# A change to a kernel

A Trainium2 kernel in raw Bass. Each change is traced through the code before it is run; then its result is given, and at the end why.

## The inputs

From the reference program:

~~~python
kernel_name = 'mk_macaron_d4_jaxref_r8_278f67'
~~~

The reference program's inputs, by name, type and shape:

~~~text
L0_attn_x: float32 [1, 2048, 128]
L0_attn_Wq: float32 [128, 1024]
L0_attn_Wk: float32 [128, 256]
L0_attn_Wv: float32 [128, 256]
L0_attn_Wconv: float32 [1536, 4]
L0_attn_Wa: float32 [128, 16]
L0_attn_Walpha: float32 [128, 16]
L0_attn_Wb: float32 [128, 4]
L0_attn_A_log: float32 [16]
L0_attn_dt_bias: float32 [16]
L0_attn_norm_w: float32 [64]
L0_attn_Wo: float32 [1024, 128]
L0_ffn_router_w: float32 [8, 128]
L0_ffn_router_b: float32 [8]
L0_ffn_expert_w: float32 [8, 128, 128]
L0_ffn_expert_b: float32 [8, 128]
L1_attn_W_in: float32 [128, 384]
L1_attn_b_in: float32 [384]
L1_attn_W_out: float32 [128, 128]
L1_attn_b_out: float32 [128]
L1_ffn_rw1: float32 [128, 128]
L1_ffn_rb1: float32 [128]
L1_ffn_rw2: float32 [128, 8]
L1_ffn_rb2: float32 [8]
L1_ffn_we1: float32 [8, 128, 512]
L1_ffn_be1: float32 [8, 512]
L1_ffn_we2: float32 [8, 512, 128]
L1_ffn_be2: float32 [8, 128]
L2_attn_guidance_trajectories: float32 [64, 128]
L2_ffn_router_gate: float32 [8, 128]
L2_ffn_w_gate: float32 [8, 512, 128]
L2_ffn_router_up: float32 [8, 128]
L2_ffn_w_up: float32 [8, 512, 128]
L2_ffn_router_down: float32 [8, 512]
L2_ffn_w_down: float32 [8, 128, 512]
L3_attn_a: float32 [128]
L3_attn_b: float32 [128]
L3_attn_w_out: float32 [128, 128]
L3_attn_b_out: float32 [128]
L3_ffn_router_w: float32 [128, 16]
L3_ffn_wg_r: float32 [16, 128, 32]
L3_ffn_wu_r: float32 [16, 128, 32]
L3_ffn_wd_r: float32 [16, 32, 128]
L3_ffn_wg_s: float32 [2, 128, 64]
L3_ffn_wu_s: float32 [2, 128, 64]
L3_ffn_wd_s: float32 [2, 64, 128]
~~~

## The kernel

This version passes the check below. Parts that the changes do not touch are left out, as marked.

~~~python
import numpy as np
import concourse.bass as bass
from concourse import mybir
from contextlib import ExitStack
F32 = mybir.dt.float32
BF16 = mybir.dt.bfloat16
ACT = mybir.ActivationFunctionType
ALU = mybir.AluOpType
AX = mybir.AxisListType
P = 128
D = 128
T = 2048
TB = 512
NB = T // TB
TPB = TB // P
LN_EPS = 1e-5
LEAD = 4
BF16_ONES = 1.0019378662109375
class Counter:
    def __init__(self, sem):
        self.sem, self.start = sem, LEAD
    def at(self, n):
        return n + (self.start + 1)
class Later:
    def __init__(self, counter, by):
        self.counter, self.by, self.sem = counter, by, counter.sem
    def at(self, n):
        return self.counter.at(n + self.by)
class Kit:
    def __init__(self, nc, stack):
        self.nc, self.stack = nc, stack
        self.counters = {n: Counter(stack.enter_context(nc.semaphore(n))) for n in COUNTERS}
        self.stage_tensors = 0
        psum = stack.enter_context(nc.psum_tensor("psum", [P, 8 * TB], F32))
        self.bank = [psum[:, b * TB:(b + 1) * TB] for b in range(8)]
        self.two_banks = [psum[:, b * TB:(b + 2) * TB] for b in (0, 2, 4, 6)]
        self.row_pair = [psum[:, b * TB:(b + 2) * TB] for b in (0, 6)]
    def sbuf(self, name, shape, dtype=F32):
        return self.stack.enter_context(self.nc.sbuf_tensor(name, shape, dtype))
    def counter(self, name):
        return self.counters[name]
# ... lines 42 to 44 left out
    def passed(self, counts):
        for name, n in counts.items():
            self.counters[name].start += n
class Carve:
    def __init__(self, region):
        self.region, self.used = region, 0
    def __call__(self, name, shape, dtype=F32):
        n = int(np.prod(shape[1:])) // (1 if dtype == F32 else 2)
        flat = self.region[0:shape[0], self.used:self.used + n]
        self.used += n
        assert self.used <= self.region.shape[1], name
# ... lines 56 to 60 left out
class Norm:
    def __init__(self, k, st, xn, left=0, apart=False, variance_bank=1, early=False, later=0):
        self.k, self.xn, self.left, self.early = k, xn, left, early
        self.bank1 = k.bank[variance_bank]
        self.square, self.sd = st("ln_square", [P, TB]), st("ln_sd", [P, P])
        self.apart = st("ln_apart", [P, TB]) if apart else None
        self.centred = Later(k.counter("ln_centred"), later)
        self.squared = Later(k.counter("ln_squared"), later)
        self.variance = Later(k.counter("ln_variance"), later)
        self.deviation = Later(k.counter("ln_deviation"), later)
        self.inverted = Later(k.counter("ln_inverted"), later)
        self.spread = Later(k.counter("ln_spread"), later)
        self.normed = Later(k.counter("ln_normed"), later)
        self.copied = k.counter("ln_copied")
# ... lines 75 to 79 left out
    def here(self, n):
        return self.xn[:, bass.ds(n * TB + self.left, TB)]
    def pe_centre(self, pe, n):
        if self.early:
            pe.wait_ge(self.copied.sem, self.copied.at(n - 1))
        else:
            pe.wait_ge(self.normed.sem, self.normed.at(n - 1))
        pe.matmul(self.k.bank[0][:, :], self.k.centre[:, :], self.k.x[:, bass.ts(n, TB)],
                  start=True, stop=True).then_inc(self.centred.sem, 1)
    def act_square(self, act, n):
        act.wait_ge(self.centred.sem, self.centred.at(n))
        act.activation(self.square[:, :], self.k.bank[0][:, :], ACT.Square).then_inc(self.squared.sem, 1)
        copy = act.activation(self.here(n) if self.apart is None else self.apart[:, :], self.k.bank[0][:, :], ACT.Copy)
# ... lines 93 to 109 left out
    def pe_spread(self, pe, n):
        pe.wait_ge(self.inverted.sem, self.inverted.at(n))
        for j in range(TPB):
            mm = pe.matmul(self.bank1[:, j * P:(j + 1) * P], self.k.ident[:, 32 * j:32 * j + 1].to_broadcast([P, P]),
                           self.sd[:, :], start=True, stop=True)
        mm.then_inc(self.spread.sem, 1)
    def dve_norm(self, dve, n, scale=None):
        dve.wait_ge(self.spread.sem, self.spread.at(n))
        here = self.here(n) if self.apart is None else self.xn[:, :]
        centred = here if self.apart is None else self.apart[:, :]
        if scale is None:
            last = dve.tensor_tensor(here, self.bank1[:, :], centred, ALU.mult)
        else:
            last = dve.scalar_tensor_tensor(here, self.bank1[:, :], scale, centred, ALU.mult, ALU.mult)
        last.then_inc(self.normed.sem, 1)
class Route:
    def __init__(self, k, st, name, experts, routers, topk, denominator, rows, bias=None, later=0):
        self.k, self.E, self.R, self.topk, self.denominator, self.bias = k, experts, routers, topk, denominator, bias
        self.rows = rows
        W = self.W = experts * routers
        G = self.G = TPB * routers
        self.logT = k.logT[name]
        self.tok = st(name + "_tok", [P, TPB, W])
        self.top = st(name + "_top", [P, G])
        self.shift = st(name + "_shift", [P, TPB, W])
        self.expo = st(name + "_expo", [P, TPB, W])
        self.score = st(name + "_score", [P, TPB, W])
        self.best = st(name + "_best", [P, G])
        self.chosen = st(name + "_chosen", [P, TPB, W])
        self.sum = st(name + "_sum", [P, 2, G])
        self.comb = st(name + "_comb", [P, TPB, W])
        self.rest = st(name + "_rest", [P, TPB, W])
        self.parts = k.parts[name]
        self.names = [name + "_" + s for s in ("logits", "logits_out", "by_token", "shifted", "exped", "weighed", "turned", "rows")]
        (self.logits, self.logits_out, self.by_token, self.shifted, self.exped, self.weighed,
         self.turned, self.rows_ready) = (Later(k.counter(s), later) for s in self.names)
    def passed(self):
        self.k.passed({n: NB for n in self.names})
    def act_logits_out(self, act, n):
        act.wait_ge(self.logits.sem, self.logits.at(n))
        src = self.k.bank[1][0:self.W, :]
        if self.bias is None:
            act.activation(self.logT[0:self.W, :], src, ACT.Copy).then_inc(self.logits_out.sem, 1)
        else:
            act.activation(self.logT[0:self.W, :], src, ACT.Identity, bias=self.bias).then_inc(self.logits_out.sem, 1)
    def pe_by_token(self, pe, n):
        pe.wait_ge(self.logits_out.sem, self.logits_out.at(n))
        for j in range(TPB):
            mm = pe.transpose(self.k.bank[1][:, j * P:(j + 1) * P], self.logT[:, j * P:(j + 1) * P],
                              self.k.ident[:, :])
# ... lines 160 to 165 left out
    def dve_choose(self, dve, n):
        k, E, G, W, g = self.k, self.E, self.G, self.W, self.by_group
# ... lines 168 to 175 left out
        dve.tensor_tensor(shift, tok, over_e(self.top[:, :]), ALU.subtract).then_inc(self.shifted.sem, 1)
# ... lines 177 to 197 left out
    def dve_weigh(self, dve, n):
        E, G, W, g = self.E, self.G, self.W, self.by_group
# ... lines 200 to 217 left out
        for part in range(3):
            dve.drain()
            dve_src = self.comb if part == 0 else self.rest
            mine3 = self.parts[:, :, part * W:(part + 1) * W]
            last = dve.tensor_copy(mine3, dve_src[:, :, :])
            if part < 2:
                dve.drain()
                dve.tensor_tensor(self.rest[:, :, :], dve_src[:, :, :], mine3, ALU.subtract)
# ... lines 226 to 229 left out
    def pe_turn_back(self, pe, n):
        pe.wait_ge(self.weighed.sem, self.weighed.at(n))
        turned = self.k.bank[1][:, 0:TB // 2].bitcast(BF16)
        for j in range(TPB):
            mm = pe.transpose(turned[:, j * P:(j + 1) * P], self.parts[:, j, :], self.k.ident_bf[:, :])
# ... lines 235 to 239 left out
class Ahead:
    def __init__(self, k, st, stage, w, loaded, xn=None, banks=(1,), later=NB, scratch=None):
        self.k, self.stage, self.w, self.loaded, self.route = k, stage, w, loaded, None
        self.xn = k.xn if xn is None else xn
        self.norm = Norm(k, st, self.xn, variance_bank=banks[0], later=NB, early=(stage == "A1"))
        self.second = Norm(k, st, self.xn, variance_bank=banks[1], later=NB) if len(banks) > 1 else None
        self.scale = w["b"] if stage == "A3" else None
        if stage == "L1":
            self.hidden = (scratch or st)("next_hidden", [P, TB])
            self.r_pre, self.r_hid = Later(k.counter("router_pre"), 0), Later(k.counter("router_hidden"), 0)
            self.route = Route(k, st, "route", 8, 1, 2, "chosen", k.rows, bias=w["rb2"], later=later)
        elif stage == "L2":
            self.route = Route(k, st, "route", 8, 2, 2, "chosen", k.rows, later=later)
        elif stage == "L3":
            self.route = Route(k, st, "wide_route", 16, 1, 2, "chosen+1e-9", k.rows, later=later)
    def pe(self, pe, step, n=0):
        if step == "centre":
            self.norm.pe_centre(pe, n)
# ... lines 258 to 261 left out
        elif self.route is None:
            return
        elif step == "hidden" and self.stage == "L1":
            pe.wait_ge(self.k.loaded, self.loaded)
# ... lines 266 to 270 left out
        elif step == "logits":
            pe.wait_ge(self.k.loaded, self.loaded)
# ... lines 273 to 279 left out
    def act(self, act, step, n=0):
# ... lines 281 to 284 left out
        elif self.route is None:
# ... lines 286 to 295 left out
    def dve(self, dve, step, n=0):
        if step == "invert":
            self.norm.dve_invert(dve, n)
        elif step == "norm":
            self.norm.dve_norm(dve, n, scale=self.scale)
        elif self.route is None:
            return
        elif step == "choose":
# ... lines 304 to 313 stand in the diff
    def block_of(n, more):
        for step in range(steps):
            main(n, step)
            if more > 0:
                route_step(n + 1, step)
            elif route_after:
                route_after(step)
            if more > 1:
                norm_step(n + 2, step)
            elif more == 1 and norm_after:
                norm_after(step)
        main(n, steps)
    with eng.Fori(0, NB - 2) as n:
        block_of(n, 2)
    block_of(NB - 2, 1)
    block_of(NB - 1, 0)
def load_meanwhile(k, block, loads):
    k.loads += len(loads)
    if loads:
        @block.sync
        def _(sp):
# ... lines 335 to 341 stand in the diff
        xn = k.xn
        rows = k.rows
        scaled = st("scaled", [P, 2, TB])
        norm = Norm(k, st, xn, variance_bank=5)
        route = Route(k, st, "route", E, 1, 1, "all", rows, bias=w["router_b"])
        spread, scale, used = (k.counter(x) for x in ("spread", "scaled", "expert_used"))
        y_ready, x_done = k.counter("y_ready"), k.counter("x_done")
        bank_y = k.bank[4]
# ... lines 350 to 355 stand in the diff
                pe.wait_ge(norm.normed.sem, norm.normed.at(n))
                pe.matmul(k.bank[1][0:E, :], w["router"], xn[:, bass.ts(n, TB)],
                          start=True, stop=True).then_inc(route.logits.sem, 1)
            def route_step(n, step):
                if step == 0:
                    logits(n)
                elif step == 1:
                    route.pe_by_token(pe, n)
                elif step == 6:
                    route.pe_turn_back(pe, n)
            def norm_step(n, step):
                if step == 0:
                    norm.pe_centre(pe, n)
                elif step == 2:
                    norm.pe_variance(pe, n)
                elif step == 5:
                    norm.pe_spread(pe, n)
# ... lines 373 to 378 left out
            def expert(n, e):
# ... lines 380 to 387 left out
                pe.matmul(bank_y[:, :], w["expert_w"][:, e, :], scaled[:, e % 2, :],
                          start=(e == 0), stop=False).then_inc(used.sem, 1)
                if e == E - 1:
                    for part in range(3):
                        mm = pe.matmul(bank_y[:, :], k.expert_b_parts[:, part, :], rows[:, bass.ts(n, TB)],
                                       start=False, stop=(part == 2))
                    mm.then_inc(y_ready.sem, 1)
            def norm_after(step):
# ... lines 396 to 402 stand in the diff
            def route_step(n, step):
                if step == 1:
                    route.act_logits_out(act, n)
                elif step == 3:
                    route.act_exp(act, n)
                elif step == 6:
                    route.act_rows(act, n)
            def norm_step(n, step):
                if step == 0:
                    norm.act_square(act, n)
                elif step == 2:
                    norm.act_deviation(act, n)
            def norm_after(step):
                ahead.act(act, {0: 'square', 2: 'deviation'}.get(step))
            def route_after(step):
                ahead.act(act, {0: 'hidden', 1: 'logits', 4: 'exp', 7: 'rows'}.get(step))
            two_ahead(act, lambda n, e: None, E, route_step, norm_step,
                      norm_after=norm_after if ahead else None, route_after=route_after if ahead else None)
        @block.vector
        def _(dve):
            def route_step(n, step):
                if step == 2:
                    route.dve_choose(dve, n)
                elif step == 3:
                    route.dve_weigh(dve, n)
            def norm_step(n, step):
                if step == 4:
                    norm.dve_invert(dve, n)
                elif step == 6:
                    norm.dve_norm(dve, n)
            def expert(n, e):
# ... lines 434 to 436 left out
                dve.wait_ge(used.sem, used.at(n * E + e - 2))
                dve.tensor_tensor(scaled[:, e % 2, :], xn[:, bass.ts(n, TB)], k.bank[2 + e % 2][:, :],
                                  ALU.mult).then_inc(scale.sem, 1)
            def add_to_x(n):
                dve.wait_ge(y_ready.sem, y_ready.at(n))
                xb = k.x[:, bass.ts(n, TB)]
                dve.scalar_tensor_tensor(xb, bank_y[:, :], 0.5, xb, ALU.mult, ALU.add).then_inc(x_done.sem, 1)
            def norm_after(step):
# ... lines 445 to 451 stand in the diff
    k.passed({"spread": NB * E, "scaled": NB * E, "expert_used": NB * E, "y_ready": NB, "x_done": NB})
def top2_silu_ffn(k, w, loads=(), begun=False, follows=None):
    nc, E, C = k.nc, 8, 4
    with ExitStack() as s:
        st = lambda name, shape, dt=F32: s.enter_context(nc.sbuf_tensor(k.fresh(name), shape, dt))
        xn = k.xn
        rows = k.rows
# ... lines 459 to 468 left out
        block = s.enter_context(nc.Block())
        load_meanwhile(k, block, loads)
        ahead = follows(k, st, later=NB) if follows else None
        @block.tensor
        def _(pe):
            def prepare(n, step):
                if step == 0:
                    norm.pe_centre(pe, n)
# ... lines 477 to 508 left out
            def expert(n, e, nxt):
# ... lines 510 to 516 left out
            for step in range(0 if begun else 8):
# ... lines 518 to 520 left out
            with pe.Fori(0, NB - 1) as n:
                for e in range(E):
                    expert(n, e, True)
                    prepare(n + 1, e)
            for e in range(E):
                expert(NB - 1, e, False)
# ... lines 527 to 534 left out
        def _(act):
# ... lines 536 to 556 left out
            def expert(n, e):
# ... lines 558 to 564 left out
            for step in range(0 if begun else 8):
                prepare(0, step)
            with act.Fori(0, NB - 1) as n:
                for e in range(E):
                    expert(n, e)
                    prepare(n + 1, e)
            for e in range(E):
                expert(NB - 1, e)
# ... lines 573 to 578 left out
        def _(dve):
# ... lines 580 to 587 left out
            def expert(n, e):
# ... lines 589 to 599 left out
            for step in range(0 if begun else 8):
                prepare(0, step)
            with dve.Fori(0, NB - 1) as n:
                for e in range(E):
                    expert(n, e)
                    prepare(n + 1, e)
            for e in range(E):
                expert(NB - 1, e)
# ... lines 608 to 618 left out
def top2_linear_ffn(k, w, loads=(), begun=False, follows=None):
    nc, E, C = k.nc, 8, 4
    with ExitStack() as s:
        st = lambda name, shape, dt=F32: s.enter_context(nc.sbuf_tensor(k.fresh(name), shape, dt))
        xn = k.xn
        rows = k.rows
        down_rows = k.down_rows
# ... lines 626 to 632 left out
        down_route = Route(k, st, "down_route", E, 1, 2, "chosen", down_rows)
# ... lines 634 to 638 left out
        block = s.enter_context(nc.Block())
        load_meanwhile(k, block, loads)
        ahead = follows(k, st, later=0, banks=(1, 2)) if follows else None
# ... lines 642 to 644 left out
        def _(pe):
            def prepare(n, step):
                if step == 0:
                    if n > 1:
                        pe.wait_ge(down_spread_out.sem, down_spread_out.at((n - 3) * E + (E - 1)))
                    norm.pe_centre(pe, n)
# ... lines 651 to 695 left out
            def down(n, e, during):
# ... lines 697 to 703 left out
                pe.matmul(k.bank[0][:, :], k.selector[E][:, e, :], down_rows[:, bass.ts(n, TB)],
# ... lines 705 to 725 left out
            for step in () if begun else (0, 1, 2, 3, 4, 7):
# ... lines 727 to 729 left out
            for n in range(NB):
# ... lines 731 to 745 left out
                for h in range(2 * C):
                    up(n, h)
                    if n == NB - 1 and ahead:
                        if h == 1:
                            pe.wait_ge(scale.sem, scale.at(NB * 2 * E - 1))
                            ahead.second.pe_centre(pe, 1)
# ... lines 752 to 767 left out
        def _(act):
# ... lines 769 to 783 left out
            if not begun:
# ... lines 785 to 828 left out
        def _(dve):
# ... lines 830 to 852 left out
            if not begun:
# ... lines 854 to 903 left out
def shared_routed_ffn(k, w, loads=(), begun=False, follows=None):
    nc, E, C = k.nc, 16, 4
    with ExitStack() as s:
        st = lambda name, shape, dt=F32: s.enter_context(nc.sbuf_tensor(k.fresh(name), shape, dt))
        xn = k.xn
        rows = k.rows
# ... lines 910 to 920 left out
        block = s.enter_context(nc.Block())
        load_meanwhile(k, block, loads)
        ahead = follows(k, st, later=0, banks=(7,)) if follows else None
        @block.tensor
        def _(pe):
            def norm_step(n, step):
                if step == 0:
                    norm.pe_centre(pe, n)
                elif step == 1:
                    norm.pe_variance(pe, n)
                elif step == 3:
                    norm.pe_spread(pe, n)
            def route_step(n, step):
                if step == 0:
                    pe.wait_ge(norm.normed.sem, norm.normed.at(n))
                    pe.matmul(k.bank[1][0:E, :], w["router"], xn[:, bass.ts(n, TB)],
                              start=True, stop=True).then_inc(route.logits.sem, 1)
                elif step == 1:
                    route.pe_by_token(pe, n)
                elif step == 3:
                    route.pe_turn_back(pe, n)
# ... lines 942 to 969 left out
            def norm_after(step):
                ahead.pe(pe, {0: 'centre', 1: 'variance', 3: 'spread'}.get(step))
            two_ahead(pe, chunk, C1, route_step, norm_step, begun=begun,
                      norm_after=norm_after if ahead else None)
        @block.scalar
        def _(act):
            def norm_step(n, step):
                if step == 0:
                    norm.act_square(act, n)
                elif step == 1:
                    norm.act_deviation(act, n)
            def route_step(n, step):
                if step == 0:
                    route.act_logits_out(act, n)
                elif step == 2:
                    route.act_exp(act, n)
                elif step == 4:
                    route.act_rows(act, n)
# ... lines 988 to 994 left out
            def norm_after(step):
                ahead.act(act, {0: 'square', 1: 'deviation'}.get(step))
            two_ahead(act, chunk, C1, route_step, norm_step, begun=begun,
                      norm_after=norm_after if ahead else None)
        @block.vector
        def _(dve):
            def norm_step(n, step):
                if step == 2:
                    norm.dve_invert(dve, n)
                elif step == 4:
                    norm.dve_norm(dve, n)
            def route_step(n, step):
                if step == 1:
                    route.dve_choose(dve, n)
                elif step == 2:
                    route.dve_weigh(dve, n)
# ... lines 1011 to 1030 left out
            def norm_after(step):
                ahead.dve(dve, {2: 'invert', 4: 'norm'}.get(step))
            two_ahead(dve, chunk, C1, route_step, norm_step, begun=begun,
                      norm_after=norm_after if ahead else None)
# ... lines 1035 to 1038 left out
def scan_attention(k, w, begun=False):
# ... lines 1040 to 1048 left out
        block = s.enter_context(nc.Block())
        @block.tensor
        def _(pe):
            def project(n):
                pe.wait_ge(scanned.sem, scanned.at(n))
                pe.wait_ge(x_done.sem, x_done.at(n - 1))
                pe.matmul(k.bank[2][:, :], w["w_out"], y[:, bass.ds(n * TB + 1, TB)],
                          start=True, stop=True).then_inc(y_ready.sem, 1)
            if not begun:
                norm.pe_centre(pe, 0)
                norm.pe_variance(pe, 0)
                norm.pe_spread(pe, 0)
            with pe.Fori(0, NB - 1) as n:
                norm.pe_centre(pe, n + 1)
                norm.pe_variance(pe, n + 1)
                norm.pe_spread(pe, n + 1)
                project(n)
            project(NB - 1)
        @block.scalar
        def _(act):
            act.activation(decay[:, :], w["a"], ACT.Tanh).then_inc(tanh_done.sem, 1)
            act.preload_act_table_set("sqrt_and_others")
            with act.Fori(1 if begun else 0, NB) as n:
                norm.act_square(act, n)
                norm.act_deviation(act, n)
        @block.vector
        def _(dve):
            dve.memset(y[:, 0:1], 0.0)
            dve.wait_ge(tanh_done.sem, tanh_done.at(0))
            if not begun:
                norm.dve_invert(dve, 0)
                norm.dve_norm(dve, 0, scale=w["b"])
            def scan(n):
                dve.drain()
                dve.tensor_tensor_scan(y[:, bass.ds(n * TB + 1, TB)], decay[:, 0:1].to_broadcast([P, TB]),
                                       driven[:, bass.ts(n, TB)], y[:, bass.ds(n * TB, 1)],
                                       ALU.mult, ALU.add).then_inc(scanned.sem, 1)
            def add_to_x(n):
                dve.wait_ge(y_ready.sem, y_ready.at(n))
                xb = k.x[:, bass.ts(n, TB)]
                dve.scalar_tensor_tensor(xb, k.bank[2][:, :], w["b_out"], xb, ALU.add,
                                         ALU.add).then_inc(x_done.sem, 1)
            with dve.Fori(0, NB - 1) as n:
                norm.dve_invert(dve, n + 1)
                scan(n)
                norm.dve_norm(dve, n + 1, scale=w["b"])
                add_to_x(n)
            scan(NB - 1)
            add_to_x(NB - 1)
    norm.passed()
    k.passed({"scan_input": 1, "scanned": NB, "y_ready": NB, "x_done": NB})
def window_attention(k, w):
    nc, G, NT = k.nc, 64, T // P
    V = P + G
    with ExitStack() as s:
# ... lines 1104 to 1124 left out
        block = s.enter_context(nc.Block())
# ... lines 1126 to 1132 left out
        def _(pe):
# ... lines 1134 to 1185 left out
            pe.matmul(k.bank[4][:, 0:G], guide_unit[:, :], k.ident[0:G, 0:G], start=True, stop=True).then_inc(guide_turn.sem, 1)
# ... lines 1187 to 1254 left out
        def _(dve):
# ... lines 1256 to 1279 left out
            def values(b):
                for t in range(TPB):
                    i = tile(b, t)
                    dve.tensor_scalar(parts[:, i, 0:P], parts[:, i, 0:P], weight[:, i:i + 1], None, ALU.mult)
                dve.wait_ge(exped.sem, exped.at(b))
                dve.reciprocal(of(total, b), of(total, b))
                dve.drain()
                dve.scalar_tensor_tensor(of(blend, b), of(total, b), 0.4, parts[:, b * TPB:(b + 1) * TPB, V], ALU.mult, ALU.mult)
                dve.drain()
                for t in range(TPB):
                    i = tile(b, t)
                    last = dve.tensor_scalar(parts[:, i, P:V], parts[:, i, P:V], blend[:, i:i + 1], None, ALU.mult)
                last.then_inc(values_ready.sem, 1)
# ... lines 1293 to 1336 left out
def softmax_attention(k, w, scratch, follows=None):
# ... lines 1338 to 1349 left out
    with ExitStack() as s:
# ... lines 1351 to 1386 left out
        kept, loaded, rows_loaded = ([k.counter(f"{x}_{b}") for b in range(2)] for x in ("qk_kept", "operands_loaded", "rows_loaded"))
# ... lines 1388 to 1396 left out
        def load_row_queries(eng, g):
            for h in range(GH):
                for qp in range(2):
                    for kp in range(2):
                        at = 32 * h + 16 * qp + 8 * kp
                        eng.dma_start(row_q[g % 2][at:at + 8, :], row_parts[qp, :, g * GH + h, :]).then_inc(rows_loaded[g % 2].sem, 16)
        with nc.Block() as block:
            @block.sync
            def _(sp):
                def store_parts(n, j):
                    sp.wait_ge(split.sem, split.at(2 * n + j))
                    for part in range(3):
                        src = parts[:, n % 2, j, part, :]
                        if j == 0:
                            sp.dma_start(q_parts[part, :, n, :, :].rearrange("d h t -> h d t"), src).then_inc(kept[n % 2].sem, 16)
# ... lines 1412 to 1425 left out
                def load_operands(g, parts):
# ... lines 1427 to 1429 left out
                    for qp in parts:
                        r = qp * 3 * HD
                        for kp in range(3):
                            sp.dma_start(q_ops[r + kp * HD:r + (kp + 1) * HD, g % 2, :, :, :].rearrange("d q h t -> d q (h t)"),
                                         q_parts[qp, :, :, heads, :].rearrange("d q h t -> d q (h t)")).then_inc(loaded[g % 2].sem, 16)
                        sp.dma_start(k_ops[r:r + 3 * HD, g % 2, :, :].rearrange("d h t -> d (h t)"),
                                     k_parts[:, :, heads, :].rearrange("k d h t -> (k d) (h t)")).then_inc(loaded[g % 2].sem, 16)
                def load_first_keys(n):
# ... lines 1438 to 1441 left out
                    for qp in range(3):
                        sp.dma_start(k_ops[qp * 3 * HD:(qp + 1) * 3 * HD, 0, :, at],
                                     k_parts[:, :, 0:GH, at].rearrange("k d h t -> (k d) h t")).then_inc(loaded[0].sem, 16)
                def load_first_queries(blocks, here):
                    for qp in range(3):
                        for kp in range(3):
                            at = (3 * qp + kp) * HD
                            sp.dma_start(q_ops[at:at + HD, 0, blocks, :, :].rearrange("d q h t -> d q (h t)"),
                                         q_parts[qp, :, blocks, 0:GH, :].rearrange("d q h t -> d q (h t)")).then_inc(here.sem, 16)
# ... lines 1451 to 1494 left out
            def _(pool):
                def split_operand(n, j):
                    pool.wait_ge(out.sem, out.at(2 * n + j))
                    part = lambda p: parts[:, n % 2, j, p, :]
# ... lines 1499 to 1504 left out
                def split_max(i):
# ... lines 1506 to 1508 left out
                    left = neg_max[:, :]
                    for part in range(3):
                        pool.tensor_copy(max_parts[:, part * n:(part + 1) * n], left)
                        pool.drain()
                        if part < 2:
                            pool.tensor_tensor(max_rest[:, :], left, max_parts[:, part * n:(part + 1) * n], ALU.subtract)
                            pool.drain()
                            left = max_rest[:, :]
                    pool.drain().then_inc(max_split.sem, 1)
                def values(g):
                    if g > 1:
                        pool.wait_ge(summed.sem, summed.at((g - 1) * QB * KT - 1))
                    bias = w["v_bias"][:, g * 32:(g + 1) * 32].rearrange("p (h d) -> p h d", d=HD)
                    for half in range(2):
                        at = slice(half * KT // 2, (half + 1) * KT // 2)
                        last = pool.tensor_tensor(v_group[g % 2][:, at, :, 0:HD],
                                                  v_all[half][:, :, g * 32:(g + 1) * 32].rearrange("p t (h d) -> p t h d", d=HD),
                                                  bias.unsqueeze(1).to_broadcast([P, KT // 2, GH, HD]), ALU.add)
                    last.then_inc(v_ready.sem, 1)
# ... lines 1528 to 1559 left out
            def _(pe):
# ... lines 1561 to 1602 left out
                def turn_max(i, before):
                    pe.wait_ge(max_split.sem, max_split.at(i))
                    pe.wait_ge(row_max.sem, row_max.at(before))
                    pe.transpose(k.bank[6][:, 0:P // 2].bitcast(BF16), max_parts[:, :],
                                 k.ident_bf[:, :]).then_inc(max_turned.sem, 1)
                def score(i, m):
                    g, kt, h, at = i // QB, m // GH, m % GH, i * TILES_OF
                    if m == 0:
                        if i == 0:
                            pe.wait_ge(loaded[0].sem, dma(loaded[0], FIRST_OPERANDS))
                        elif i == 1:
                            pe.wait_ge(queries_loaded.sem, dma(queries_loaded, 9))
                        elif i % QB == 0:
                            pe.wait_ge(loaded[g % 2].sem, dma(loaded[g % 2], OPERANDS * ((g + 1) // 2) + (FIRST_OPERANDS if g == 2 else 0)))
# ... lines 1617 to 1809 left out
CH = 128
# ... lines 1811 to 1818 left out
def project_and_convolve(k, w, scratch, by_head):
# ... lines 1820 to 1837 left out
    steps = st("steps", [P, 2, CH])
# ... lines 1839 to 2039 left out
        def _(sp):
            with sp.Fori(0, NB) as n:
                for j in range(TILES):
                    sp.wait_ge(silu.sem, silu.at(n * TILES + j))
                    sp.dma_start(scratch[bass.ts(n, TPB), :, j, :].rearrange("c p t -> p c t"),
                                 out[:, j % 4, :].rearrange("p (c t) -> p c t", t=CH)).then_inc(kept[j % 4].sem, 16)
            sp.wait_ge(dve_step.sem, dve_step.at(2))
            for rows, t in zip(by_head, (since, steps)):
                sp.dma_start(rows.rearrange("(i c) h t -> (c h) i t", i=2), t[:, :, :]).then_inc(rows_kept.sem, 16)
            for b in range(4):
                sp.wait_ge(kept[b].sem, 16 * NB * TILES // 4 + kept[b].start)
            sp.wait_ge(rows_kept.sem, 32 + rows_kept.start)
# ... lines 2052 to 2057 left out
def run_chunks(k, w, scratch, by_head):
    nc = k.nc
    G, R, HD, PAIRS = 4, 4, 64, 2
# ... lines 2061 to 2066 left out
    steps = [st(f"steps{b}", [P, G, R * CH]) for b in range(2)]
# ... lines 2068 to 2098 left out
    with nc.Block() as block:
        @block.sync
        def _(sp):
# ... lines 2102 to 2105 left out
            def load_qkv(c, b):
                sp.dma_start(qkv[b][:, :, :], scratch[bass.ds(c, 1), :, :, :].rearrange("c p j t -> p (c j) t")
                             ).then_inc(loaded.sem, 16)
# ... lines 2109 to 2117 left out
            def chunk(c, b, nxt, prev):
                if nxt:
# ... lines 2120 to 2122 left out
                    sp.wait_ge(loaded.sem, all_of(loaded, c))
# ... lines 2124 to 2132 left out
        def _(pe):
            def turn_keys(c, b):
                pe.wait_ge(loaded.sem, all_of(loaded, c))
# ... lines 2136 to 2138 left out
            def score(c, b, u, p):
                if u == 0:
                    pe.wait_ge(loaded.sem, all_of(loaded, c))
# ... lines 2142 to 2195 left out
            def turn_o(c, after_state):
                pe.wait_ge(o_scaled.sem, o_scaled.at(c))
                for p in range(PAIRS):
# ... lines 2199 to 2202 left out
                    for r in range(R):
                        mm = pe.transpose(k.bank[7 - p][:, r * CH:(r + 1) * CH], o[:, p, r, :, :].rearrange("p h f -> p (h f)"),
                                          k.ident[:, :])
# ... lines 2206 to 2280 left out
        def _(pool):
            def scale_x(c, b, u):
                for p in range(PAIRS):
                    if u == 0:
                        pool.wait_ge(since_here.sem, all_of(since_here, c, 2))
                        pool.wait_ge(loaded.sem, all_of(loaded, c))
# ... lines 2287 to 2328 left out
        def _(dve):
            def scan_decays(c, b, gs):
                dve.wait_ge(steps_here.sem, all_of(steps_here, c))
                dve.wait_ge(kd_ready.sem, kd_ready.at(c * 2 - 3))
                for g in gs:
                    dve.tensor_tensor_scan(flat(decay[b][:, g, :, :]), steps[b][:, g, :], flat(own_step[:, :, :]), 0.0,
# ... lines 2335 to 2416 left out
            def prologue():
                dve.memset(state[0][:, :, :, :, :], 0.0)
                for r in range(R):
                    dve.tensor_copy(own_step[:, r, :], k.ident[:, :])
# ... lines 2421 to 2437 left out
COUNTERS = (
# ... lines 2439 to 2448 left out
    + ["gka_" + x for x in (
        "made", "copied", "convolved", "kept_0", "kept_1", "kept_2", "kept_3", "silu", "k_squared", "haloed", "taps_ready",
        "z_made", "z_out", "sums_made", "sums_out", "act_step", "dve_step", "steps_turned", "rows_kept",
        "loaded", "steps_here", "since_here", "gates", "decay_made", "turned", "kv", "kd", "scores", "masked",
# ... lines 2453 to 2462 left out
def pieces(**a):
# ... lines 2464 to 2466 left out
    def selector(width, groups, of):
        s = np.zeros((3 * width, groups, P), f)
        for part in range(3):
            for e in range(width):
                for grp in range(groups):
                    for m in range(P):
                        if of(grp, m) == e:
                            s[part * width + e, grp, m] = 1
        return np.concatenate([s.reshape(3 * width, groups * P), np.zeros((P - 3 * width, groups * P), f)], 0)
    out = {
        "const": {
            "centre": eye - f(1 / D), "mean": np.full((P, P), 1 / D, f), "ident": eye,
# ... lines 2479 to 2482 left out
        "select": {
            "selector8": selector(8, 8, lambda g, m: g), "selector16": selector(16, 16, lambda g, m: g),
            "chunk_selector": selector(16, 4, lambda g, m: 4 * g + m // 32),
        },
        "L0": {
            "expert_w": t(a["L0_ffn_expert_w"], 2, 0, 1).reshape(D, -1),
            "router": a["L0_ffn_router_w"].T, "router_b": a["L0_ffn_router_b"][:, None],
            "expert_b": np.concatenate([a["L0_ffn_expert_b"]] * 3 + [np.zeros((P - 24, D), f)], 0),
        },
        "L1": {
# ... lines 2493 to 2495 left out
            "be2": a["L1_ffn_be2"].T,
# ... lines 2497 to 2499 left out
        "L2": {
            "router_gate_up": np.concatenate([a["L2_ffn_router_gate"].T, a["L2_ffn_router_up"].T], 1),
# ... lines 2502 to 2512 left out
        "A3": {
            "w_out": a["L3_attn_w_out"].T, "a": a["L3_attn_a"][:, None], "b": a["L3_attn_b"][:, None],
# ... lines 2515 to 2529 left out
        "A1": {
            "qk": a["L1_attn_W_in"][:, 0:256],
            "qk_bias": a["L1_attn_b_in"][0:256].reshape(2, P).T,
            "row_k": np.repeat(a["L1_attn_W_in"][:, 128:160].reshape(D, 4, 1, 8), 4, 2).reshape(D, P),
            "row_q": np.repeat(a["L1_attn_W_in"][:, 0:32].reshape(D, 4, 1, 8), 4, 2).reshape(D, P),
            "row_bias": np.stack([np.repeat(a["L1_attn_b_in"][at:at + 32].reshape(4, 1, 8), 4, 1).reshape(P) for at in (128, 0)], 1),
            "row_less": np.stack([np.tile(np.repeat(np.array(rest, f), 8), 4) for rest in ((0, -1, 0, -1), (0, 0, -1, -1))], 1),
# ... lines 2537 to 2542 left out
        "A2": {
            "guide_rows": a["L2_attn_guidance_trajectories"],
            "step": eye - np.eye(P, k=1, dtype=f), "step_over": -np.eye(P, k=1 - P, dtype=f),
            "band": np.array([[band_weight(t - j) for t in range(P)] for j in range(P)], f),
            "band_over": np.array([[band_weight(t + P - j) for t in range(P)] for j in range(P)], f),
            "band_first": np.array([[first_weight(t, j) if t < WIN else band_weight(t - j) for t in range(P)]
# ... lines 2549 to 2557 left out
def packed(group):
    where, at = {}, 0
    for name, p in group.items():
        where[name] = (p.shape[0], at, at + p.shape[1])
        at += p.shape[1]
    whole = np.zeros((P, at), np.float32)
    for name, p in group.items():
        rows, a, b = where[name]
        whole[0:rows, a:b] = p
    return whole, where
STAGES = (
    ("L0", ("A0", "conv_rows")), ("A0", ()), ("L0", ("L1", "A1")),
# ... lines 2570 to 2573 left out
def build(nc, dram, where, x_in, x_out, stages=STAGES):
    with ExitStack() as stack:
        k = Kit(nc, stack)
        resident = {g: k.sbuf("w_" + g, list(dram[g].shape)) for g in ("const", "L0")}
        width = {g: dram[g].shape[1] for g in dram}
        first = k.sbuf("w_A0_or_L3_A3", [P, max(width["A0"], width["L3"] + width["A3"])])
        k.first = first
        second = k.sbuf("w_gates_or_A1_or_A2", [P, max(NCH * GATES, width["A1"], width["A2"])])
        resident.update(A0=first[:, 0:width["A0"]], L3=first[:, 0:width["L3"]],
                        A3=first[:, width["L3"]:width["L3"] + width["A3"]],
                        A1=second[:, 0:width["A1"]], A2=second[:, 0:width["A2"]])
        big = k.sbuf("big", [P, 24576])
        resident["L2"] = big[:, 0:dram["L2"].shape[1]]
        resident["L1"] = big[:, 12500:12500 + dram["L1"].shape[1]]
        def piece(group, name):
            rows, a, b = where[group][name]
            t = resident[group]
            return t[0:rows, a:b]
        k.big_scaled = big[:, 12500:12500 + 16 * TB].rearrange("p (i t) -> p i t", t=TB)
        k.big_low = big[:, 0:12500]
        resident["conv_rows"] = big[:, 20000:20000 + 2048]
        k.conv_rows = resident["conv_rows"].rearrange("p (q i c) -> p q i c", q=4, i=4)
# ... lines 2596 to 2600 left out
        k.x = k.sbuf("x", [P, T])
        k.xn = k.sbuf("xn", [P, T])
        k.centre, k.mean, k.ident, k.ln_eps = (piece("const", n) for n in ("centre", "mean", "ident", "ln_eps"))
        k.descending = {E: piece("const", f"descending{E}") for E in (8, 16)}
        k.ident_bf = k.sbuf("ident_bf", [P, P], BF16)
        sel8 = k.sbuf("selector8_bf", [P, 8 * P], BF16)
        sel16 = k.sbuf("selector16_bf", [P, 16 * P], BF16)
        selc = k.sbuf("chunk_selector_bf", [P, 4 * P], BF16)
        k.selector = {8: sel8[:, :].rearrange("r (e m) -> r e m", m=P), 16: sel16[:, :].rearrange("r (e m) -> r e m", m=P)}
        k.chunk_selector = selc[:, :].rearrange("r (e m) -> r e m", m=P)
        k.rows = k.sbuf("rows", [P, T], BF16)
        k.down_rows = k.sbuf("down_rows", [P, T], BF16)
        k.logT = {n: k.sbuf(n + "_logT", [P, TB]) for n in ("route", "down_route", "wide_route")}
        k.parts = {n: k.sbuf(n + "_parts", [P, TPB, P], BF16) for n in k.logT}
# ... lines 2615 to 2657 stand in the diff
        L1["we1"] = L1["we1"].rearrange("d (e c h) -> d e c h", c=4, h=P)
        L1["we2"] = L1["we2"].rearrange("h (e c d) -> h e c d", c=4, d=D)
        L2 = {n: piece("L2", n) for n in where["L2"]}
        L2["gate"] = L2["gate"].rearrange("d (e c h) -> d e c h", c=4, h=P)
        L2["up"] = L2["up"].rearrange("d (e c h) -> d e c h", c=4, h=P)
        L2["down"] = L2["down"].rearrange("h (e c d) -> h e c d", c=4, d=D)
        L2["router_down"] = L2["router_down"].rearrange("h (c e) -> h c e", e=8)
        L3 = {n: piece("L3", n) for n in where["L3"]}
        for n in ("gate", "up", "down"):
            L3[n] = L3[n].rearrange("d (c h) -> d c h", h=P)
        A0 = {n: piece("A0", n) for n in where["A0"]}
# ... lines 2669 to 2672 left out
        A1 = {n: piece("A1", n) for n in where["A1"]}
        A1["qk"] = A1["qk"].rearrange("d (j c) -> d j c", j=2)
        scratch = (nc.dram_tensor("q_parts", [3, 8, NB, 16, TB], BF16).ap(), nc.dram_tensor("k_parts", [3, 8, 16, T], BF16).ap(),
                   nc.dram_tensor("row_parts", [2, 8, 16, T], BF16).ap(),
                   nc.dram_tensor("inverse_rows", [4, TB], F32).ap())
        A3 = {n: piece("A3", n) for n in where["A3"]}
        A2 = {n: piece("A2", n) for n in where["A2"]}
        load = lambda *groups: [(resident[g][:, :], dram[g]) for g in groups]
        weights = {"L0": L0, "A0": A0, "L1": L1, "A1": A1, "L2": L2, "A2": A2, "L3": L3, "A3": A3}
        normed_to = {"A1": k.xn[:, :], "A3": k.big_upper[:, 0:T]}
        def next_one(name):
            return lambda kit, st, **more: Ahead(kit, st, name, weights[name], 16 * kit.loads, xn=normed_to.get(name), **more)
        begun = False
        for i, (name, groups) in enumerate(stages):
            loads = load(*groups)
            after = stages[i + 1][0] if i + 1 < len(stages) else None
# ... lines 2689 to 2695 stand in the diff
                top2_silu_ffn(k, L1, loads, begun, follows)
            elif name == "A1":
                softmax_attention(k, A1, scratch, follows)
            elif name == "L2":
                top2_linear_ffn(k, L2, loads, begun, follows)
            elif name == "A2":
                window_attention(k, A2)
            elif name == "L3":
                shared_routed_ffn(k, L3, loads, begun, follows)
            elif name == "A3":
                scan_attention(k, A3, begun)
            begun = follows is not None
        with nc.Block() as block:
            @block.sync
            def _(sp):
                sp.dma_start(x_out, k.x[:, :]).then_inc(stored, 16)
                sp.wait_ge(stored, 16)
def kernel(**inputs):
    import concourse.bacc as _bacc
    from concourse.bass_utils import run_bass_kernel_spmd as _run
    x = np.ascontiguousarray(inputs["L0_attn_x"][0].T)
# ... lines 2717 to 2720 left out
    out = nc.dram_tensor("out_0_dram", [P, T], F32, kind="ExternalOutput").ap()
    build(nc, {g: args["in_" + g] for g in groups}, {g: where for g, (_, where) in groups.items()}, args["in_x"], out)
    r = _run(nc, [arrays], core_ids=[0])
    return np.ascontiguousarray(r.results[0]["out_0_dram"].T)[None]
~~~

## The check

Each version is built for the chip and then run in the instruction-level simulator with its race detector on. The run must end, and the outputs must be finite and agree with the reference within bounds. A version can fail by a data race, a semaphore race, a deadlock, NaN or inf, wrong values, a read of memory that it has not written, or a refusal by the build. The simulator fills memory that was never written with NaN and refuses most reads of bytes that still belong to an earlier tile. The race detector takes semaphore waits and drains, with what follows from them, as order. Queue order serves between TensorE's matmuls and transposes, except in the row-tile case below; on another engine it does not order a compute instruction's write after an earlier compute instruction's read, whatever the distance. It also counts as data races, when nothing orders them, two engines on one PSUM bank and 32-partition quadrant, reads included; two matmuls from different row tiles of one tiling mode into one bank and quadrant; and two Pool instructions in which different Q7 cores both read or both write the same 16 partitions, the cores being counted from each operand's start partition. A wait on an engine's compute instruction covers its earlier compute instructions. Most reads of SBUF or PSUM bytes last written under another tensor's name are refused, padding included.

## Change 1, to the kernel above

~~~diff
--- before.py
+++ after.py
@@ -304,10 +304,44 @@
             self.route.dve_choose(dve, 0)
         elif step == "weigh":
             self.route.dve_weigh(dve, 0)
-def two_ahead(eng, main, steps, route_step, norm_step, begun=False, norm_after=None, route_after=None):
+class Opening:
+    def __init__(self, k, here, weights_here, x_here, select, where, expert_b, bias_rest, casts):
+        self.k, self.here, self.weights_here, self.x_here = k, here, weights_here, x_here
+        self.select, self.where, self.expert_b, self.bias_rest, self.casts = select, where, expert_b, bias_rest, casts
+    def pe_centre(self, pe, n):
+        if n == 0:
+            pe.wait_ge(self.here, 32)
+        else:
+            pe.wait_ge(self.x_here, 16)
+    def pe_logits(self, pe):
+        pe.wait_ge(self.weights_here, 16)
+    def cast(self, eng, name):
+        rows, a, b = self.where[name]
+        eng.tensor_copy(self.casts[name][:, :], self.select[0:rows, a:b])
+    def dve(self, dve):
+        k, left = self.k, self.expert_b
+        dve.wait_ge(self.weights_here, 16)
+        for part in range(3):
+            dve.tensor_copy(k.expert_b_parts[:, part, :], left)
+            dve.drain()
+            if part < 2:
+                dve.tensor_tensor(self.bias_rest[:, :], left, k.expert_b_parts[:, part, :], ALU.subtract)
+                dve.drain()
+                left = self.bias_rest[:, :]
+        dve.tensor_copy(k.ident_bf[:, :], k.ident)
+        dve.wait_ge(k.loaded, 16)
+        self.cast(dve, "selector8")
+        dve.drain()
+    def pool(self, pool):
+        pool.wait_ge(self.k.loaded, 16)
+        self.cast(pool, "selector16")
+        self.cast(pool, "chunk_selector")
+def two_ahead(eng, main, steps, route_step, norm_step, begun=False, norm_after=None, route_after=None, between=None):
     if not begun:
         for step in range(steps):
             norm_step(0, step)
+        if between:
+            between()
         for step in range(steps):
             route_step(0, step)
             norm_step(1, step)
@@ -335,7 +369,7 @@
             for region, array in loads:
                 sp.dma_start(region, array).then_inc(k.loaded, 16)
             sp.wait_ge(k.loaded, 16 * k.loads)
-def top1_ffn(k, w, loads=(), follows=None):
+def top1_ffn(k, w, loads=(), follows=None, opening=None):
     nc, E = k.nc, 8
     with ExitStack() as s:
         st = lambda name, shape, dt=F32: s.enter_context(nc.sbuf_tensor(k.fresh(name), shape, dt))
@@ -350,6 +384,10 @@
         block = s.enter_context(nc.Block())
         load_meanwhile(k, block, loads)
         ahead = follows(k, st, later=NB, banks=(5,)) if follows else None
+        if opening:
+            @block.gpsimd
+            def _(pool):
+                opening.pool(pool)
         @block.tensor
         def _(pe):
             def logits(n):
@@ -396,7 +434,18 @@
                 ahead.pe(pe, {0: 'centre', 2: 'variance', 5: 'spread'}.get(step))
             def route_after(step):
                 ahead.pe(pe, {0: 'hidden', 1: 'logits', 2: 'by_token', 7: 'turn'}.get(step))
-            two_ahead(pe, expert, E, route_step, norm_step,
+            def first(n, step):
+                if opening and step == 0:
+                    opening.pe_centre(pe, n)
+                norm_step(n, step)
+            if opening:
+                for step in range(E):
+                    first(0, step)
+                opening.pe_logits(pe)
+                for step in range(E):
+                    route_step(0, step)
+                    first(1, step)
+            two_ahead(pe, expert, E, route_step, norm_step, begun=opening is not None,
                       norm_after=norm_after if ahead else None, route_after=route_after if ahead else None)
         @block.scalar
         def _(act):
@@ -445,7 +494,7 @@
                 ahead.dve(dve, {4: 'invert', 6: 'norm'}.get(step))
             def route_after(step):
                 ahead.dve(dve, {3: 'choose', 5: 'weigh'}.get(step))
-            two_ahead(dve, expert, E, route_step, norm_step,
+            two_ahead(dve, expert, E, route_step, norm_step, between=(lambda: opening.dve(dve)) if opening else None,
                       norm_after=norm_after if ahead else None, route_after=route_after if ahead else None)
     norm.passed()
     route.passed()
@@ -2615,43 +2664,40 @@
         k.expert_b_parts = k.sbuf("expert_b_parts", [P, 3, D], BF16)
         bias_rest = k.sbuf("bias_rest", [P, D])
         k.loaded = stack.enter_context(nc.semaphore("loaded"))
-        k.loads = 4
-        cast = stack.enter_context(nc.semaphore("constants_cast"))
+        k.loads = 1
+        here, weights_here, x_here = (stack.enter_context(nc.semaphore(n)) for n in ("first_here", "first_weights_here", "x_here"))
         stored = stack.enter_context(nc.semaphore("stored"))
         select = big[:, 12500:12500 + dram["select"].shape[1]]
+        def lead(eng, part):
+            for name in list(k.counters)[part::4]:
+                eng.sem_inc(k.counters[name].sem, LEAD)
         with nc.Block() as block:
             @block.sync
             def _(sp):
-                for region, array in ((k.x[:, :], x_in), *((resident[g][:, :], dram[g]) for g in ("const", "L0")),
-                                      (select, dram["select"])):
-                    sp.dma_start(region, array).then_inc(k.loaded, 16)
-                for name in k.counters:
-                    sp.sem_inc(k.counters[name].sem, LEAD)
-                sp.wait_ge(k.loaded, 16 * k.loads)
+                sp.dma_start(resident["const"][:, :], dram["const"]).then_inc(here, 16)
+                sp.dma_start(k.x[:, 0:TB], x_in[:, 0:TB]).then_inc(here, 16)
+                sp.dma_start(resident["L0"][:, :], dram["L0"]).then_inc(weights_here, 16)
+                sp.dma_start(k.x[:, TB:T], x_in[:, TB:T]).then_inc(x_here, 16)
+                sp.dma_start(select, dram["select"]).then_inc(k.loaded, 16)
+                lead(sp, 0)
             @block.gpsimd
             def _(pool):
-                for t in (k.rows, k.down_rows, *k.logT.values()):
+                for t in k.logT.values():
                     pool.memset(t[:, :], 0.0)
                 for t in k.parts.values():
                     pool.memset(t[:, :, :], 0.0)
                 pool.drain()
+            @block.tensor
+            def _(pe):
+                lead(pe, 1)
+            @block.scalar
+            def _(act):
+                lead(act, 2)
             @block.vector
             def _(dve):
-                dve.wait_ge(k.loaded, 16 * k.loads)
-                left = piece("L0", "expert_b")
-                for part in range(3):
-                    dve.tensor_copy(k.expert_b_parts[:, part, :], left)
-                    dve.drain()
-                    if part < 2:
-                        dve.tensor_tensor(bias_rest[:, :], left, k.expert_b_parts[:, part, :], ALU.subtract)
-                        dve.drain()
-                        left = bias_rest[:, :]
-                dve.tensor_copy(k.ident_bf[:, :], k.ident)
-                for name, t in (("selector8", sel8), ("selector16", sel16), ("chunk_selector", selc)):
-                    rows, a, b = where["select"][name]
-                    dve.tensor_copy(t[:, :], select[0:rows, a:b])
-                dve.drain().then_inc(cast, 1)
-                dve.wait_ge(cast, 1)
+                lead(dve, 3)
+        opening = Opening(k, here, weights_here, x_here, select, where["select"], piece("L0", "expert_b"), bias_rest,
+                          {"selector8": sel8, "selector16": sel16, "chunk_selector": selc})
         L0 = {n: piece("L0", n) for n in where["L0"]}
         L0["expert_w"] = L0["expert_w"].rearrange("d (e o) -> d e o", o=D)
         L1 = {n: piece("L1", n) for n in where["L1"]}
@@ -2689,7 +2735,7 @@
             hosts = {"L0": ("L1",), "L1": ("A1", "L2"), "A1": ("L1",), "L2": ("L3",), "L3": ("A3",)}
             follows = next_one(after) if after in hosts.get(name, ()) else None
             if name == "L0":
-                top1_ffn(k, L0, loads, follows)
+                top1_ffn(k, L0, loads, follows, opening if i == 0 else None)
             elif name == "A0":
                 gated_kernel_attention(k, A0, scratch0, by_head0)
             elif name == "L1":
~~~

### Trace

1. The hunks in order.
   - Class `Opening` is new: waits on `here` (32), `x_here` (16), `weights_here` (16) and `k.loaded` (16), and casts into `expert_b_parts`, `ident_bf` and the three selectors.
   - `two_ahead` gains `between`, called after the norm of block 0.
   - `top1_ffn` takes `opening` and gains a Pool body when it is given.
   - The tensor body runs its own prologue and passes `begun=opening is not None`.
   - The vector body passes `between`.
   - `build` sets `k.loads = 1` and adds three semaphores. SP no longer waits in the first block, and the leads are spread over four engines. The memsets of `k.rows` and `k.down_rows` go, and the Vector preparation moves out.
   - The call passes `opening if i == 0`.

2. Leads. `list(k.counters)[part::4]` with parts 0 to 3 covers every counter once, each with `LEAD` = 4, as before. `Counter.at(-1)` is -1 + 5 = 4, so waits on "block -1" need the lead and nothing more. The increments belong to the first `nc.Block`, and the waits to later ones. The old leads on SP met waits on other engines across that same block boundary. The count closes.

3. First operands on TensorE. `pe_centre(0)` follows `pe.wait_ge(self.here, 32)`. Exactly two DMAs increment `here`, `const` and `k.x[:, 0:TB]`, so 32 means both have landed. An early +1 from either cannot reach 32 without all the others. The next centre, n = 1, waits `x_here` 16, which has a single DMA covering columns 512 to 2047, so blocks 1, 2 and 3 are covered. Closed.

4. Readers of `const` and x on other engines. ScalarE's first use is behind `act.wait_ge(self.centred.sem, ...)`, whose matmul waited on `here`. VectorE's `add_to_x` waits `y_ready`, later on TensorE than both x waits. These reads are closed by those waits.

5. L0 weights. `opening.pe_logits(pe)` waits `weights_here` 16 before `route_step(0, 0)` reads `w["router"]`. One DMA increments it. ScalarE reads `bias=self.bias` after `logits`, so it inherits the wait, and VectorE waits for itself before `expert_b`. Closed.

6. TensorE prologue. The new loops are norm steps 0 to 7 for block 0, the weight wait, then route steps for 0 interleaved with norm steps for 1. The old `if not begun` body has the same order, and `begun=True` then skips it. For the repeat of L0 at stage index 2, `opening` is None and the old path runs. No matmul is duplicated or lost.

7. VectorE order. `dve_norm(0)` precedes `between()`, and `route_step(0, 2)` comes after. TensorE's reads of `ident_bf` wait on `weighed`, which VectorE raises later than `dve.drain()` in `Opening.dve`. The selector8 read follows the rows, which follow `weighed`. `expert_b_parts` is read after those. Closed for the destinations, provided their sources had landed.

8. Sources of the casts: `select`. The DMA is `sp.dma_start(select, dram["select"]).then_inc(k.loaded, 16)`, issued last in the first block with no SP wait after it; only `lead(sp, 0)` follows. Does anything else increment `k.loaded` before the readers are past their wait?
   - Stage 0 is `("L0", ("A0", "conv_rows"))`, so `loads` has two entries.
   - `load_meanwhile` in the same block as the casts runs `k.loads += len(loads)`, giving 3. SP's body begins directly with `for region, array in loads:` and `sp.dma_start(region, array).then_inc(k.loaded, 16)`. No wait on 16 stands before it.
   - The only SP wait, `sp.wait_ge(k.loaded, 16 * k.loads)` = 48, comes after both.

9. Running that: three DMAs (`select`, A0, conv_rows) may be in flight on one semaphore, which climbs in single steps from up to 16 DMA engines each, to 48. VectorE does `dve.wait_ge(k.loaded, 16)` and Pool `pool.wait_ge(self.k.loaded, 16)`. With 12 from select and 4 from A0 the value is 16 while a quarter of select is missing. The Trainium skill's DMA page describes exactly this: two in-flight DMAs sharing one semaphore let a wait pass on the later one's early completions, and completion is not FIFO per issuing engine.

10. Might the block boundary finish the DMA? The code supplies explicit waits for DMA completion elsewhere: the last block has `sp.wait_ge(stored, 16)`, and the old first block ended SP with `sp.wait_ge(k.loaded, 16 * k.loads)`. A boundary that synchronises engines says nothing of SP's outstanding DMA. `run_chunks` also has SP wait on `all_of(loaded, c)` inside `chunk`, and the softmax stage gives the later queries their own `queries_loaded`. The old kernel met no trouble because all four first loads were complete before stage 0, and the printed waits on `loaded` there ask for the full count. Nothing printed orders select's increments before those of A0, so the suspicion stays open as a fault.

11. Does the same fault make a data race? `cast` reads `self.select[0:rows, a:b]`, bytes that the select DMA writes, and its only order is that ambiguous wait. The unordered read is a consequence; the ambiguous wait comes before it in the program.

12. Region overlap. `select` has 1024 + 2048 + 512 = 3584 columns at 12500, ending at 16084. `conv_rows` starts at 20000, and A0 lies in `first`. No clash.

13. Pool additions. `tensor_copy` from fp32 SBUF to bf16 SBUF is legal for Pool. Source and destination both start at partition 0, so each core keeps to its 16 partitions. `selector16` and `chunk_selector` are first needed by 16-expert routing in L3, many blocks later. No fault.

14. Removed memset of `rows` and `down_rows`. The bias matmul reads `rows[:, bass.ds(n * TB...)]`-sized slices across 128 partitions. `pe_turn_back` transposes `self.parts[:, j, :]`, 128 columns of which those past 3W are zeroed by Pool, so 128 rows of the bank are defined. Whether `act_rows` copies all 128 stands in left-out lines. This stays a minor unknown.

15. Weighing. The certain structural fault is the wait for 16 on `k.loaded` by VectorE and Pool, while SP adds 32 more to the same semaphore with no order between. It exists on every schedule as an ambiguous wait, whatever the timing. The stale read of `select` ranks after it, and the `rows` question last. The forecast is a semaphore race.

Verdict before the run: it fails with a semaphore race (chance of passing: 13 in 100).

### Result

The version failed with a semaphore race.

~~~text
SemaphoreRace: Pool (I-247) waits for semaphore $250 loaded >= 16, which can be met by SP (I-56) (incremented it to 16) and also by SP (I-242) (incremented it to 48): on hardware the wait may pass after either.
~~~

## Trying a fix

Steps 8 and 9 already found this: Pool (I-247) waits for `loaded >= 16`, met by `select` from SP (I-56) or reached on the way to SP (I-242)'s 48. VectorE's wait for 16 has the same slip. SP must wait out the earlier loads before adding more; this serves both readers without another semaphore.

~~~diff
--- before.py
+++ after.py
@@ -363,8 +363,10 @@
     block_of(NB - 1, 0)
 def load_meanwhile(k, block, loads):
+    earlier = k.loads
     k.loads += len(loads)
     if loads:
         @block.sync
         def _(sp):
+            sp.wait_ge(k.loaded, 16 * earlier)
             for region, array in loads:
                 sp.dma_start(region, array).then_inc(k.loaded, 16)
~~~

At stage 0, `earlier` is 1, so SP waits for 16 before issuing the A0 and `conv_rows` loads. Their increments then follow all those of `select`, and both waits for 16 become unambiguous. Totals stay 16, 48 and upward, and later stages repeat a wait already met, so no deadlock follows. The remaining risks are the dropped memsets of `rows` and the last Pool casts, which rely on the block boundary; both look sound. Chance of passing: 85 in 100.

The patched version passed the check.

The pass confirms that one wait on SP makes both waits for 16 unambiguous; the patched version was not run on a chip. The patch cures the fault. It gives up the overlap of the `A0` and `conv_rows` DMAs with the `select` DMA, while TensorE's early start stays. The pass does not test the later stages' repeated waits alone; they add no new order, since SP has already waited for those totals.

## Why change 1 failed

A wait for at least a count is safe from an increment that it did not count if that increment is ordered after the wait, or after the increments that it did count. The Trainium skill's DMA page gives the ground: up to 16 engines post single increments. Before the change, SP and VectorE waited for all four first loads inside the first block. A chip is exposed too: `cast` could read part of `select` too early (not run).

The trace in hindsight. The forecast was right, for the right cause. Steps 8 and 9 decided it and hold. Step 13 puts the first need of `selector16` in L3, but L2's `Route(k, st, "route", 8, 2, ...)` already has W = 16, so L2 likely reads it sooner; its reading lines are left out, and L2 is still a later stage than the cast. Step 10 left open how a block boundary treats an outstanding DMA; the message settles that it does not separate the increments. Step 14 rested on left-out lines of `act_rows`; the patched version leaves the removed memsets removed and passes, so the simulator found no unwritten read there.

To carry over. When a load's completion wait is moved out of its block into a later one, check whether other DMAs on the same semaphore can be issued before that load has landed. If so, and the wait asks for less than the total with them, give the load its own semaphore, let the issuing engine wait for it before it issues the others, or let the reader wait for the total.
